# A change to a kernel

A Trainium2 kernel in raw Bass. Each change is traced through the code before it is run; then its result is given, and at the end why.

## The inputs

From the reference program:

~~~python
kernel_name = 'mk_flamingo_gated_d2_seqx_r4_a7a548'
~~~

The reference program's inputs, by name, type and shape:

~~~text
x: float32 [16, 256, 256]
ctx_1024: float32 [16, 256, 256]
g_xattn: float32 [2]
g_ffn: float32 [2]
L0_xattn_igate_w: float32 [8, 768]
L0_xattn_igate_b: float32 [8]
L0_xattn_fgate_w: float32 [8, 768]
L0_xattn_fgate_b: float32 [8]
L0_xattn_ln_scale: float32 [256]
L0_ffn_W_fc: float32 [1024, 256]
L0_ffn_b_fc: float32 [1024]
L0_ffn_A_fc: float32 [16, 256]
L0_ffn_B_fc: float32 [1024, 16]
L0_ffn_W_proj: float32 [256, 1024]
L0_ffn_b_proj: float32 [256]
L0_ffn_A_proj: float32 [16, 1024]
L0_ffn_B_proj: float32 [256, 16]
L1_xattn_Wq: float32 [256, 256]
L1_xattn_Wkv: float32 [256, 512]
L1_xattn_Wc: float32 [256, 256]
L1_ffn_router_w: float32 [256, 8]
L1_ffn_router_b: float32 [8]
L1_ffn_w1: float32 [8, 256, 512]
L1_ffn_b1: float32 [8, 512]
L1_ffn_w2: float32 [8, 512, 256]
L1_ffn_b2: float32 [8, 256]
L1_ffn_sw1: float32 [2, 256, 512]
L1_ffn_sb1: float32 [2, 512]
L1_ffn_sw2: float32 [2, 512, 256]
L1_ffn_sb2: float32 [2, 256]
~~~

## The kernel

This version passes the check below. Parts that the changes do not touch are left out, as marked.

~~~python
from contextlib import ExitStack
import numpy as np
import concourse.bass as bass
from concourse import mybir
from concourse.alu_op_type import AluOpType as ALU
F32 = mybir.dt.float32
F32R = mybir.dt.float32r
BF16 = mybir.dt.bfloat16
ACT = mybir.ActivationFunctionType
AX = mybir.AxisListType
RMAX = bass.bass_isa.ReduceOp.max
P = 128
# ... lines 13 to 21 left out
def after(engine, semaphore, value):
    if not isinstance(value, int) or value > 0:
        engine.wait_ge(semaphore, value)
# ... lines 25 to 28 left out
def cleared_semaphores(nc, ctx, prefix):
# ... lines 30 to 32 left out
    def semaphore(name):
# ... lines 34 to 64 left out
    B, S, D, H = 16, 256, 256, 8
    DH = D // H
    J = S // P
    LO = 32
    HALF = P // 2
class FirstInputs:
    def __init__(self, nc, ctx, sem, ctx_in, ctx_t, ln_scale, ln_s, m_dram):
        S, D, H, J = Mlstm.S, Mlstm.D, Mlstm.H, Mlstm.J
        self.ln_s = ln_s
        self.c_raw = ctx.enter_context(nc.sbuf_tensor("a_c_raw0", [P, J, D], F32))
        self.kt = ctx.enter_context(nc.sbuf_tensor("a_kt0", [P, J, S], F32))
# ... lines 76 to 89 left out
        for some, loaded in self.halves():
# ... lines 91 to 103 left out
        for some, loaded in self.halves():
# ... lines 105 to 109 left out
class LoraWeights:
    LATE = 2
    BANKS = 4
    def __init__(self, nc, ctx, w_fc_t, rank):
        self.ctx = ctx
        def sb(name, shape, dt=F32R):
            return ctx.enter_context(nc.sbuf_tensor("b_" + name, shape, dt))
        self.R, self.D, self.FF = rank, 256, w_fc_t.shape[2]
        self.KD, self.KF = self.D // P, self.FF // P
# ... lines 119 to 141 left out
    def hold_banks(self, nc):
        self.banks = self.ctx.enter_context(nc.psum_tensor("b_banks", [P, self.BANKS, 512], F32))
# ... lines 144 to 178 left out
class GateRows:
    HALVES = 2
    LAST = 2
    def __init__(self, nc, ctx, sem, tok_all, ident, m_dram):
        B, S, H, J = Mlstm.B, Mlstm.S, Mlstm.H, Mlstm.J
        def sb(name, shape):
            return ctx.enter_context(nc.sbuf_tensor("ar_" + name, shape, F32))
# ... lines 186 to 200 left out
    def place(self, queue, n, source, placed):
        H, S, LO = Mlstm.H, Mlstm.S, Mlstm.LO
        for at, dst in ((0, self.f), (LO, self.gate_i)):
            for b in range(2):
                row = H * (2 * n + b)
                at_b = Mlstm.HALF * b + at
                queue.dma_start(dst[row:row + H, :], source[at_b:at_b + H, :]).then_inc(placed, 16)
# ... lines 208 to 242 left out
        rows, done = ((self.a, self.a_done), (self.thr, self.thr_done))[i]
# ... lines 244 to 259 left out
    B, S, H, J = Mlstm.B, Mlstm.S, Mlstm.H, Mlstm.J
# ... lines 261 to 264 left out
        sem = cleared_semaphores(nc, ctx, "a_")
        first = FirstInputs(nc, ctx, sem, ctx_in, ctx_t, ln_scale, lora.ln_s, m_dram)
        rows = GateRows(nc, ctx, sem, tok_all, ident, m_dram)
# ... lines 268 to 271 left out
def mlstm_gates(nc, src, x_all, tanh_g, ident, half_neg, ctx_t, gate_w, gate_b, qt_all, rows, lora, first):
    B, S, D, H, J, LO, HALF = Mlstm.B, Mlstm.S, Mlstm.D, Mlstm.H, Mlstm.J, Mlstm.LO, Mlstm.HALF
    T = 2 * J
    TOK = T * P
    STEPS = B // 2
    R, G = lora.R, lora.G
    with ExitStack() as ctx:
        def sb(name, shape, dt=F32):
            return ctx.enter_context(nc.sbuf_tensor("ag_" + name, shape, dt))
        def bank(name, shape):
            return ctx.enter_context(nc.psum_tensor("ag_" + name, shape, F32))
        sem = cleared_semaphores(nc, ctx, "ag_")
# ... lines 284 to 286 left out
        kt = [sb(f"kt{u}", [P, 2, TOK]) for u in range(STEPS)]
# ... lines 288 to 320 left out
        def _(sync):
# ... lines 322 to 325 left out
            def place(n):
                sync.wait_ge(rows_done, n + 1)
                place_rows(sync, n)
# ... lines 329 to 408 left out
        def _(dve):
# ... lines 410 to 447 left out
            def split_down():
# ... lines 449 to 457 left out
                hi, lo = [lora.w2[:, :, D + R * k:D + R * (k + 1)] for k in range(2)]
# ... lines 459 to 534 left out
def mlstm_heads(nc, sem, x_all, tanh_g, ident, half_neg, ctx_in, ctx_t, qt_all, m_dram, tok_all, rows, lora, first):
    B, S, D, H, DH, J = Mlstm.B, Mlstm.S, Mlstm.D, Mlstm.H, Mlstm.DH, Mlstm.J
    SCALE = float(DH) ** -0.5
    W = S + P
    R = 2
# ... lines 540 to 550 left out
    with ExitStack() as ctx:
        def sb(name, shape, dt=F32):
            return ctx.enter_context(nc.sbuf_tensor("a_" + name, shape, dt))
        ln_s = first.ln_s
        c_raw = [first.c_raw, sb("c_raw1", [P, J, D])]
        kt = [first.kt, sb("kt1", [P, J, S])]
# ... lines 557 to 609 left out
        def _(pool):
# ... lines 611 to 626 left out
            def update_x(n):
# ... lines 628 to 630 left out
                for j in range(J):
                    pool.wait_ge(scaled, J * n + j + 1)
                    xs = x_all[:, J * n + j, :]
# ... lines 634 to 700 left out
        def _(dve):
# ... lines 702 to 704 left out
            def weigh(n, h):
                k = n * H + h
                dve.wait_ge(qk_done, k + PAIR)
                dve.wait_ge(decay_done, 2 * (k + PAIR))
                after(dve, cv_done, k + PAIR - CR)
                at, banks = slice(h, h + PAIR), slice(h % QUAD, h % QUAD + PAIR)
                dve.scalar_tensor_tensor(out=c_mat[:, at, :], in0=qk[:, banks, 0:W], scalar=SCALE, in1=decay[:, at, :],
                                         op0=ALU.mult, op1=ALU.mult).then_inc(c_done, PAIR)
# ... lines 713 to 795 left out
        def _(pe):
            def scores(n, c):
                u = n % R
                cols = slice(n * S, (n + 1) * S)
                for i in range(QUAD):
                    after(pe, c_done, n * H + QUAD * (c - 1) + i + 1)
                    rows = slice(DH * i, DH * (i + 1))
                    pe.matmul(qk[:, i, 0:S], kt[u][rows, c, 0:P], qt_all[rows, c, cols], start=True, stop=True)
                for i in range(QUAD):
                    rows = slice(DH * i, DH * (i + 1))
                    pe.matmul(qk[:, i, S:W], kt[u][rows, c, P:S], qt_all[rows, c, n * S + P:(n + 1) * S],
                              start=True, stop=True).then_inc(qk_done, 1)
# ... lines 808 to 868 left out
class AttnInputs:
    J, S, D, H = 2, 256, 256, 16
# ... lines 871 to 874 left out
    Q_PARTS, K_PARTS = ("hi", "hi", "lo"), ("hi", "lo", "hi")
    def __init__(self, nc, ctx, kept, t):
        def sb(name, shape, dt=F32):
            return ctx.enter_context(nc.sbuf_tensor("c_" + name, shape, dt, side="right"))
        J, S, D = self.J, self.S, self.D
# ... lines 880 to 886 left out
        self.q_split = {part: sb(f"q_{part}", [P, 2, S], F32R) for part in ("hi", "lo")}
        self.k_split = {part: sb(f"k_{part}", [P, 2, S], F32R) for part in ("hi", "lo")}
        self.q_placed, self.k_placed, self.minus_placed = [kept.enter_context(nc.semaphore(f"c_{k}_placed0")) for k in ("q", "k", "minus")]
    def place(self, queue, split, parts, part, dst, placed):
        for r in range(self.PARTS):
            for k in range(2):
                if parts[r] == part:
                    row = self.HALF * k + r
                    queue.dma_start(dst[row:row + self.K3 - r:self.PARTS, :, :].bitcast(F32),
                                    split[part][:, k, :].bitcast(F32)).then_inc(placed, 16)
# ... lines 897 to 900 left out
def phase_lora_ffn(nc, x_all, tanh_g, ident, half_neg, passed, lora, attn):
    D, FF, G, WIDE = lora.D, lora.FF, lora.G, lora.WIDE
    T = 4
    TOK = T * P
    CHUNKS = x_all.shape[1] // T
    KD, KF = D // P, FF // P
    HR = 3
    GR = 2
    EARLY = 5
    LAST = T - 1
    HT = lora.late_hn.shape[1]
    with ExitStack() as ctx:
        def sb(name, shape, dt=F32):
            return ctx.enter_context(nc.sbuf_tensor("b_" + name, shape, dt))
        def bank(name, shape):
            return ctx.enter_context(nc.psum_tensor("b_" + name, shape, F32))
        sem = cleared_semaphores(nc, ctx, "b_")
# ... lines 918 to 929 left out
        hid = [lora.banks[:, i, :] for i in range(HR)]
# ... lines 931 to 939 left out
        gelu_hi = sem("gelu_hi")
        gelu_lo = sem("gelu_lo")
        y_done, x_added, x_biased = sem("y_done"), sem("x_added"), sem("x_biased")
# ... lines 943 to 1028 left out
        def _(pool):
# ... lines 1030 to 1034 left out
            def bias_x(n):
                pool.wait_ge(z_done, n * T + T)
                for t in range(T):
                    xs = x_all[:, n * T + t, :]
# ... lines 1039 to 1044 left out
            def late_update():
# ... lines 1046 to 1049 left out
                for t in range(HT):
                    pool.wait_ge(h_scaled, t + 1)
                    xs = x_all[:, CHUNKS * T - HT + t, :]
# ... lines 1053 to 1072 left out
            pool.tensor_scalar(a_rstd[:], a_mv[:, :, 1], LN_EPS, None, ALU.add).then_inc(a_var_eps, 1)
# ... lines 1074 to 1078 left out
        def _(dve):
# ... lines 1080 to 1105 left out
            def split_gelu(n, m):
                dve.wait_ge(gelu_hi, n * KF + m + 1)
# ... lines 1108 to 1110 left out
            def add_x(n, t):
                dve.wait_ge(y_done, n * T + t + 1)
                dve.wait_ge(x_biased, n * T + T)
                xs = x_all[:, n * T + t, :]
                dve.scalar_tensor_tensor(out=xs, in0=y[t][:, 0:D], scalar=lora.scale[:, 1:2], in1=xs,
                                         op0=ALU.mult, op1=ALU.add).then_inc(x_added, 1)
# ... lines 1117 to 1196 left out
            dve.tensor_tensor(attn.k_split["lo"][:], halves(K_BANK), attn.k_split["hi"][:], ALU.subtract).then_inc(a_k_lo_done, 1)
            first_norm(range(attn.J, AT))
            dve.wait_ge(a_q_hi_done, 1)
            dve.scalar_tensor_tensor(out=attn.q_split["lo"][:], in0=halves(Q_BANK), scalar=attn.SCALE, in1=attn.q_split["hi"][:],
                                     op0=ALU.mult, op1=ALU.subtract).then_inc(a_q_lo_done, 1)
# ... lines 1202 to 1217 left out
        def _(pe):
# ... lines 1219 to 1229 left out
            def base(n, m):
                if m >= HR:
                    pe.wait_ge(gelu_hi, n * KF + m + 1 - HR)
                lora.base(pe, hid[m % HR], m)
            def raised(m):
                lora.raised(pe, hid[m % HR], m).then_inc(hid_done, 1)
            def hidden(n, tail):
                for m in range(KF):
                    base(n, m)
                    if m == 0:
                        pe.wait_ge(low_lo_done, n + 1)
                    raised(m)
                    if tail and m == 1:
                        turn_low2(n - 1)
                    if tail and m == 3:
                        close(n - 1)
# ... lines 1246 to 1254 left out
            def outputs(n):
                transpose_z(n + 1, 0)
                pe.wait_ge(gelu_lo, GR + n * KF + EARLY)
                for t in range(T):
                    pe.wait_ge(x_added, n * T + t + 1)
                    for m in range(EARLY):
                        product(t, m)
                transpose_z(n + 1, 1)
                pe.wait_ge(gelu_lo, GR + n * KF + KF)
                for t in range(T):
                    for m in range(EARLY, KF):
                        mm = product(t, m)
                    mm.then_inc(sums_done, 1)
                    if t == 1:
                        lower(n + 1)
# ... lines 1270 to 1275 left out
            def first_keys():
                pe.wait_ge(gelu_hi, CHUNKS * KF - 2)
# ... lines 1278 to 1285 left out
            def first_queries():
                pe.wait_ge(gelu_hi, CHUNKS * KF - 1)
# ... lines 1288 to 1295 left out
            def outputs_last(n):
                first_rows()
                pe.wait_ge(gelu_lo, GR + n * KF + EARLY)
                for t in range(LAST):
                    pe.wait_ge(x_added, n * T + t + 1)
                    for m in range(EARLY):
                        product(t, m)
                    if t == 0:
                        first_keys()
                first_queries()
                pe.wait_ge(gelu_lo, GR + n * KF + KF)
                for t in range(LAST):
                    for m in range(EARLY, KF):
                        mm = product(t, m)
                    mm.then_inc(sums_done, 1)
                pe.wait_ge(x_added, n * T + T)
                for m in range(KF):
                    mm = product(LAST, m)
                    if m == KF // 2:
                        turn_low2(n, range(LAST))
                mm.then_inc(sums_done, 1)
                close(n, range(LAST))
                turn_low2(n, range(LAST, T))
                close(n + 1, range(LAST, T))
            def turn_low2(n, some=range(T)):
                pe.wait_ge(low2_kept, n * T + some.stop)
# ... lines 1322 to 1324 left out
            def close(n, some=range(T)):
                pe.wait_ge(low2_lo_done, n + 1)
                for t in some:
                    pe.matmul(y[t][:, 0:D], low2[:, t * P:(t + 1) * P], up[:, FF:FF + D], start=False, stop=True,
                              skip_group_check=True).then_inc(y_done, 1)
# ... lines 1330 to 1335 left out
class RoutedRows:
    TILES = 4
    EARLY = 3
    E, KD, FF = 8, 2, 512
    def __init__(self, nc, ctx, router_w, w1_in):
        def sb(name, shape, dt=F32R):
            return ctx.enter_context(nc.sbuf_tensor("d_" + name, shape, dt))
# ... lines 1343 to 1347 left out
        self.banks = [ctx.enter_context(nc.psum_tensor(f"d_bank{i}", [P, 512], F32)) for i in range(self.EARLY)]
# ... lines 1349 to 1351 left out
def phase_attention(nc, x_all, ident, half_neg, attn, routed):
    B, S, D, H = 16, 256, 256, 16
    DH = D // H
    J = S // P
    HALF, PARTS, K3, SCALE = attn.HALF, attn.PARTS, attn.K3, attn.SCALE
    PAIRS = H // 2
# ... lines 1358 to 1361 left out
    R = 3
# ... lines 1363 to 1366 left out
    Q_PARTS, K_PARTS = attn.Q_PARTS, attn.K_PARTS
    PLACED = 16 * 2 * PARTS
    with ExitStack() as ctx:
        def sb(name, shape, dt=F32):
            return ctx.enter_context(nc.sbuf_tensor("c_" + name, shape, dt))
        sem = cleared_semaphores(nc, ctx, "c_")
# ... lines 1373 to 1375 left out
        q_split, k_split = attn.q_split, attn.k_split
        va = [sb(f"va{i}", [P, J, H, OSLOT]) for i in range(R)]
        qt = [attn.qt0] + [sb(f"qt{i}", [P, PAIRS, S], F32R) for i in range(1, R)]
        kt = [attn.kt0] + [sb(f"kt{i}", [P, PAIRS, S], F32R) for i in range(1, R)]
# ... lines 1380 to 1386 left out
        def pb(name, shape):
            return ctx.enter_context(nc.psum_tensor("c_" + name, shape, F32))
# ... lines 1389 to 1410 left out
        k_done, k_hi_done, k_lo_done = sem("k_done"), sem("k_hi_done"), sem("k_lo_done")
        v_done, va_done = sem("v_done"), sem("va_done")
        q_placed = [attn.q_placed] + [sem(f"q_placed{i}") for i in range(1, R)]
        k_placed = [attn.k_placed] + [sem(f"k_placed{i}") for i in range(1, R)]
# ... lines 1415 to 1418 left out
        o_turned, rden_done, y_done, y_turned = sem("o_turned"), sem("rden_done"), sem("y_done"), sem("y_turned")
# ... lines 1420 to 1428 left out
        def _(sync):
# ... lines 1430 to 1432 left out
            def place_k(n):
                after(sync, t_done, H * (n - R + 1))
                sync.wait_ge(k_hi_done, n + 1)
                attn.place(sync, k_split, K_PARTS, "hi", kt[n % R], k_placed[n % R])
                sync.wait_ge(k_lo_done, n + 1)
                attn.place(sync, k_split, K_PARTS, "lo", kt[n % R], k_placed[n % R])
            def place_q(n):
                after(sync, t_done, H * (n - R + 1))
                sync.wait_ge(q_hi_done, n + 1)
                attn.place(sync, q_split, Q_PARTS, "hi", qt[n % R], q_placed[n % R])
                sync.wait_ge(q_lo_done, n + 1)
                attn.place(sync, q_split, Q_PARTS, "lo", qt[n % R], q_placed[n % R])
            def place_maxima(n):
                sync.wait_ge(m_row_done, n + 1)
                for k in range(2):
                    row = HALF * k + K3
                    sync.dma_start(qt[n % R][row:row + 2, :, :].bitcast(F32),
                                   m_row[2 * PAIRS * k:2 * PAIRS * (k + 1), :].bitcast(F32)).then_inc(m_placed[n % R], 16)
            load(2)
# ... lines 1452 to 1458 stand in the diff
            for n in range(B):
                if n + 2 < B:
                    place_q(n + 2)
# ... lines 1462 to 1468 left out
                if n + 3 < B:
                    place_k(n + 3)
        @block.gpsimd
        def _(pool):
            def split_context(n):
                after(pool, c_loaded[n % CR], 16 * (n // CR))
                after(pool, v_done, n)
# ... lines 1476 to 1478 left out
            def rstds(n):
                pool.wait_ge(mv_done, J * n + J)
                after(pool, z_done, J * n)
                pool.tensor_scalar(rstd[:], mean_var[:, :, 1], LN_EPS, None, ALU.add).then_inc(var_eps, 1)
# ... lines 1483 to 1501 left out
            pool.tensor_scalar(d_rstd[:], d_mv[:, :, 1], LN_EPS, None, ALU.add).then_inc(d_var_eps, 1)
# ... lines 1503 to 1505 left out
        def _(act):
# ... lines 1507 to 1509 left out
            def split_k(n):
                act.wait_ge(k_done, n + 1)
                if n >= 1:
                    act.wait_ge(k_placed[(n - 1) % R], PLACED * ((n - 1) // R + 1))
                act.activation(k_split["hi"][:], odd_bank(n)[:], ACT.Copy).then_inc(k_hi_done, 1)
            def split_q(n):
# ... lines 1516 to 1518 left out
                act.activation(q_split["hi"][:], even_bank(n)[:], ACT.Copy, scale=SCALE).then_inc(q_hi_done, 1)
            def keep_values(n):
                act.wait_ge(v_done, n + 1)
# ... lines 1522 to 1545 left out
            for done in (q_hi_done, k_hi_done, zt_hi_done):
                act.sem_inc(done, 1)
            act.activation(primed[:], half_neg[:, 0:1], ACT.Exp).then_inc(primed_done, 1)
            split_zt(1)
            act.wait_ge(built, R)
# ... lines 1551 to 1556 stand in the diff
            split_k(2)
            for n in range(B):
                for s in range(PAIRS):
                    exps(n, s)
# ... lines 1561 to 1581 left out
        def _(dve):
# ... lines 1583 to 1598 left out
            def split_k(n):
                dve.wait_ge(k_hi_done, n + 1)
                dve.tensor_tensor(k_split["lo"][:], odd_bank(n)[:], k_split["hi"][:], ALU.subtract).then_inc(k_lo_done, 1)
            def split_q(n):
                dve.wait_ge(q_hi_done, n + 1)
                dve.scalar_tensor_tensor(out=q_split["lo"][:], in0=even_bank(n)[:], scalar=SCALE, in1=q_split["hi"][:],
                                         op0=ALU.mult, op1=ALU.subtract).then_inc(q_lo_done, 1)
            def maxima(n, p):
                for k in range(2):
                    h = n * H + 2 * p + k
                    dve.wait_ge(s_done, h + 1)
                    dve.tensor_reduce(mx[n % 2][:, :, k, p:p + 1], s_ps[h % SB], AX.X, ALU.max).then_inc(max_done, 1)
# ... lines 1611 to 1616 left out
            def divide(n, half):
# ... lines 1618 to 1623 left out
                dve.tensor_tensor(y[:, :, half * P:(half + 1) * P].rearrange("p j (h d) -> p j h d", d=DH), turned[:, :, :, 0:DH],
                                  rden[:, half].unsqueeze(3).to_broadcast([P, J, H // 2, DH]), ALU.mult).then_inc(y_done, 1)
# ... lines 1626 to 1628 left out
            def add_x(n):
                dve.wait_ge(out_done, n + 1)
                xs = x_all[:, J * n:J * n + J, :]
                dve.tensor_tensor(xs, xs, odd_bank(n)[:], ALU.add).then_inc(x_done, 1)
            def routed_stats(some):
                dve.wait_ge(x_done, 2)
                for t in some:
                    dve.bn_stats(d_stats[:, t, :], x_all[:, t, :]).then_inc(d_stats_done, 1)
                for t in some:
                    dve.wait_ge(d_stats_done, t + 1)
                    dve.bn_aggr(d_mv[:, t, :], d_stats[:, t, :]).then_inc(d_mv_done, 1)
            def routed_norm(some):
                dve.wait_ge(d_rstd_done, 1)
                for t in some:
# ... lines 1643 to 1646 left out
                dve.tensor_tensor(routed.zt_lo[r], d_zt_ps[r], routed.zt_hi[r], ALU.subtract).then_inc(d_zt_lo_done, 1)
            for done in (stats_done, mv_done, z_done):
                dve.sem_inc(done, FIRST * J)
            for done in (q_lo_done, k_lo_done, zt_lo_done):
# ... lines 1651 to 1666 stand in the diff
            split_k(2)
            for n in range(B):
                for s in range(PAIRS):
                    if s == 4 and n >= 1:
# ... lines 1671 to 1673 left out
                    n_max, p_max = divmod(n * PAIRS + s + LEAD, PAIRS)
                    if n_max < B:
                        maxima(n_max, p_max)
                        if p_max == PAIRS - 1:
# ... lines 1678 to 1703 left out
        def _(pe):
            def transpose_z(n):
                pe.wait_ge(z_done, J * n + J)
                after(pe, k_lo_done, min(n, 2))
# ... lines 1708 to 1712 left out
            def project_k(n):
                pe.wait_ge(ct_lo_done, n + 1)
                after(pe, va_done, min(n, 2))
                after(pe, y_done, 2 * (n - 3) + 1)
# ... lines 1717 to 1722 left out
            def project_q(n):
                pe.wait_ge(zt_lo_done, n + 1)
                for k in range(2):
                    cols = slice(k * P, (k + 1) * P)
                    for c in range(2):
# ... lines 1728 to 1741 stand in the diff
                    pe.wait_ge(q_placed[u], PLACED * (n // R + 1))
                    pe.wait_ge(k_placed[u], PLACED * (n // R + 1))
                first = n * H + 2 * p
                after(pe, max_done, first + 2 - SB)
                for j in range(J):
                    for k in range(2):
                        rows = slice(HALF * k, HALF * k + K3)
                        mm = pe.matmul(s_ps[(first + k) % SB][:, j, :], qt[u][rows, p, j * P:(j + 1) * P], kt[u][rows, p, :],
                                       start=True, stop=True)
                        if j == J - 1:
                            mm.then_inc(s_done, 1)
            def turn_max(n):
                pe.wait_ge(m_tok_done, n + 1)
                pe.wait_ge(zt_lo_done, min(n + 3, FIRST))
                pe.wait_ge(k_lo_done, min(n + 2, 3))
# ... lines 1757 to 1761 left out
            def shifted_scores(n, p):
# ... lines 1763 to 1769 left out
                for i in range(J):
                    for k in range(2):
                        rows = slice(HALF * k, HALF * k + K_MAX)
                        mm = pe.matmul(t_bank(n, p, k)[:, i, :], kt[u][rows, p, i * P:(i + 1) * P], qt[u][rows, p, :], start=True, stop=True)
# ... lines 1774 to 1787 left out
            def turn_outputs(n, half):
# ... lines 1789 to 1792 left out
                else:
                    pe.wait_ge(y_done, 2 * n + 1)
                    pe.wait_ge(k_lo_done, min(n + 4, B))
# ... lines 1796 to 1799 left out
            def turn_y(n):
                pe.wait_ge(y_done, 2 * n + 2)
# ... lines 1802 to 1832 left out
                    three_passes(pe, routed.banks[m][:, 0:S], (routed.w1_hi[:, c, cols], routed.w1_lo[:, c, cols]),
                                 (routed.zt_hi[0][:, c, :], routed.zt_lo[0][:, c, :]), c == 0, c == routed.KD - 1)
            for done in (q_done, k_done, zt_done):
                pe.sem_inc(done, 1)
# ... lines 1837 to 1852 stand in the diff
            for p in range(LEAD - PAIRS):
                scores(1, p)
            pe.wait_ge(attn.minus_placed, 32)
            pe.wait_ge(minus_placed, 32 * (R - 1))
            for n in range(B):
                for s in range(PAIRS):
                    if n < B - 1 or s == 0:
                        shifted_scores(n, s)
                    if n == B - 1 and s + 1 < PAIRS:
                        shifted_scores(n, s + 1)
                    n_max, p_max = divmod(n * PAIRS + s + LEAD, PAIRS)
                    if n_max < B:
                        scores(n_max, p_max)
# ... lines 1866 to 1869 left out
                    if s == 3 and n + 2 < B:
                        project_v(n + 2)
# ... lines 1872 to 1895 left out
def moe_sizes(x_all, router_w, w2_in):
    class S:
        D, E, NE, FF = 256, router_w.shape[2], w2_in.shape[0], w2_in.shape[2] * P
        TILES = x_all.shape[1]
        T = 2
        TOK = T * P
        CHUNKS = TILES // T
        KD, KF = D // P, FF // P
        TOP = 2
# ... lines 1905 to 1909 left out
def phase_moe(nc, x_all, tanh_g, ident, half_neg, passed, routed, router_w, router_b, w1_in, b1_in, w2_in, b2_in, out):
# ... lines 1911 to 1914 left out
    with ExitStack() as ctx:
        def sb(name, shape, dt=F32):
            return ctx.enter_context(nc.sbuf_tensor("d_" + name, shape, dt))
        sem = cleared_semaphores(nc, ctx, "d_")
        class M:
            prob = sb("prob", [P, S.TILES, S.TOP])
# ... lines 1921 to 1923 left out
            half_tanh = sb("half_tanh", [P, 1])
# ... lines 1925 to 1934 left out
            banks = routed.banks + [ctx.enter_context(nc.psum_tensor(f"d_bank{i}", [P, 512], F32)) for i in range(routed.EARLY, 8)]
# ... lines 1936 to 1966 left out
def moe_route(nc, S, M, ctx, sem_of, x_all, tanh_g, ident, half_neg, routed, w1_in, router_b, b1_in, w2_in, z_rows, zt_kept):
    E, NE, KD, KF, FF, D, T, TOK, TOP = S.E, S.NE, S.KD, S.KF, S.FF, S.D, S.T, S.TOK, S.TOP
    TILES, CHUNKS = S.TILES, S.CHUNKS
    HR, GR = 3, 4
# ... lines 1971 to 1975 left out
    GT = 4 * T
# ... lines 1977 to 1981 left out
    def sb(name, shape, dt=F32):
        return ctx.enter_context(nc.sbuf_tensor("dr_" + name, shape, dt))
    def sem(name):
        return sem_of("r_" + name)
# ... lines 1986 to 2024 left out
    with nc.sbuf_tensor("dr_z", [P, TILES - routed.TILES, D], F32) as z:
# ... lines 2026 to 2039 left out
    hid_done, gelu_hi, gelu_full, gelu_lo = sem("hid_done"), sem("gelu_hi"), sem("gelu_full"), sem("gelu_lo")
    y_done, x_added = sem("y_done"), sem("x_added")
# ... lines 2042 to 2050 left out
    def on_sync(sync):
# ... lines 2052 to 2094 left out
        for half in range(2):
            sync.wait_ge(scattered[half], 16 * TILES * TOP // 2)
# ... lines 2097 to 2100 left out
    def on_gpsimd(pool):
        def rstds(q):
            pool.wait_ge(mv_done, PT * (q + 1))
            pool.tensor_scalar(rstd[q % NR][:], mean_var[q % NR][:, :, 1], LN_EPS, None, ALU.add).then_inc(var_eps, 1)
            pool.wait_ge(var_eps, q + 1)
            pool.tensor_tensor(rstd[q % NR][:], rstd[q % NR][:], half_neg[:, 0:PT], ALU.pow).then_inc(rstd_done, 1)
        def scatter(i):
            group, place = i // GT, i % GT
# ... lines 2109 to 2111 left out
            pool.wait_ge(gelu_hi, KF * (2 * group + 3) + apart)
# ... lines 2113 to 2137 left out
    def on_scalar(act, turn_experts):
# ... lines 2139 to 2145 left out
        def hidden(n, m):
            act.wait_ge(hid_done, n * KF + m + 1)
            after(act, gelu_lo, n * KF + m + 1 - GR)
            if m == 0:
                after(act, y_done, n - 1)
            act.activation(g_full[:, m % GR, :], hid_bank(n, m)[:, 0:TOK], ACT.Gelu, bias=b1[:, E, m:m + 1]).then_inc(gelu_full, 1)
            act.activation(g_hi[n % 2][:, m, :], hid_bank(n, m)[:, 0:TOK], ACT.Gelu, bias=b1[:, E, m:m + 1]).then_inc(gelu_hi, 1)
# ... lines 2153 to 2188 left out
    def on_vector(dve, turn_experts):
# ... lines 2190 to 2207 left out
        def hidden(n, m):
            dve.wait_ge(gelu_hi, n * KF + m + 1)
            dve.wait_ge(gelu_full, n * KF + m + 1)
            dve.tensor_tensor(g_lo[n % 2][:, m, :], g_full[:, m % GR, :], g_hi[n % 2][:, m, :], ALU.subtract).then_inc(gelu_lo, 1)
        def output(n):
            dve.wait_ge(y_done, n + 1)
            xs = x_all[:, T * n:T * (n + 1), :]
            dve.scalar_tensor_tensor(out=xs, in0=y_bank(n, n % 2), scalar=M.half_tanh[:, 0:1], in1=xs, op0=ALU.mult, op1=ALU.add).then_inc(x_added, 1)
# ... lines 2216 to 2228 left out
        def mark(g):
# ... lines 2230 to 2235 left out
            dve.tensor_tensor(both[g % 2][:, 0:GT, :], pick[:, :, 0, :], pick[:, :, 1, :], ALU.add).then_inc(both_done, 1)
# ... lines 2237 to 2287 left out
        def prepare_biases():
            dve.tensor_scalar(M.half_tanh[:], tanh_g[:, 3:4], 1.0 / (NE - E), None, ALU.mult).then_inc(ready, 1)
# ... lines 2290 to 2345 left out
    def on_tensor(pe, turn_experts):
# ... lines 2347 to 2374 left out
        def hidden(n, m):
            if m == 0:
                if n < DIRECT:
                    pe.wait_ge(zt_lo_done, n + 1)
                else:
                    pe.wait_ge(zt_loaded[n % 2], 16 * ((n - DIRECT) // 2 + 1))
            after(pe, gelu_hi, n * KF + m + 1 - HR)
            tokens = (zt_hi[n], zt_lo[n]) if n < DIRECT else (zt_in[n % 2][:, 0], zt_in[n % 2][:, 1])
            multiply(hid_bank(n, m), m, tokens)
# ... lines 2384 to 2389 left out
        def hidden_late(n, u):
            pe.wait_ge(zt_loaded[u], 8 * (n - u) + (16 - 16 * ((DIRECT + 1 - u) // 2)))
            for m in range(KF):
                if isinstance(n, int) and n == MID:
                    if m < HR:
                        pe.wait_ge(gelu_hi, MID * KF - (MID * KF - 1 - m) % HR)
                    else:
                        pe.wait_ge(pos_done, GROUPS - 1)
                else:
                    pe.wait_ge(gelu_hi, KF * n + (m + 1 - KF))
                multiply(M.banks[m], m, (zt_in[u][:, 0], zt_in[u][:, 1]))
        def output(n, u):
# ... lines 2402 to 2417 left out
            mm.then_inc(y_done, 1)
# ... lines 2419 to 2456 left out
    stage.gelu_lo, stage.y_done, stage.x_added, stage.exp_done, stage.den, stage.diff = gelu_lo, y_done, x_added, exp_done, den, diff
    return stage
def moe_experts(nc, S, M, ctx, sem_of, route, ident, passed, w1_in, w2_in, b2_in, z_rows, y_rows, zt_kept):
    E, KD, KF, FF, D, T, TOK = S.E, S.KD, S.KF, S.FF, S.D, S.T, S.TOK
    HR, AHEAD = 4, 2
    ORDER = (("load_w", 3), ("begin", 1), ("split_w", 2), ("load", 4), ("turn_in", 2), ("first", 1), ("second", 0))
    def sem(name):
        return sem_of("e_" + name)
    def one(name, shape, dt=F32):
        return ctx.enter_context(nc.sbuf_tensor(f"de_{name}", shape, dt))
# ... lines 2467 to 2476 left out
    hid = M.banks[0:HR]
# ... lines 2478 to 2486 left out
    hid_done, gelu_full, gelu_hi, gelu_lo = sem("hid_done"), sem("gelu_full"), sem("gelu_hi"), sem("gelu_lo")
    y_done, y_copied = sem("y_done"), sem("y_copied")
# ... lines 2489 to 2513 left out
    def on_sync(sync):
# ... lines 2515 to 2525 left out
        def store(i, u):
            if isinstance(i, int) and i == LAST_TILE - 1:
                sync.wait_ge(hid_done, KF * LAST_TILE)
                for n in (1, 2):
                    load_kept(n)
            if isinstance(i, int) and i == AHEAD:
                sync.dma_start(s1_raw, w1_in[S.NE - 1, :, 0:KD * FF].rearrange("p (c f) -> p c f", c=KD)).then_inc(last_loaded, 16)
                load_kept(0)
            if isinstance(i, int) and i == LAST_TILE - 2:
                sync.wait_ge(last_lo, 1)
                sync.dma_start(s2_raw, w2_in[S.NE - 1]).then_inc(last_loaded, 16)
            sync.wait_ge(y_copied, i + 1)
            sync.dma_start(y_rows[bass.ds(i * TOK, TOK), :].rearrange("(t p) d -> p t d", p=P), ys[u][:]).then_inc(stored[u], 16)
# ... lines 2539 to 2542 left out
    def on_gpsimd(pool):
# ... lines 2544 to 2558 left out
        def share_bias():
            shared = out_bias[:, E, :]
            pool.wait_ge(bias_loaded, 16)
            for e in range(E + 1, S.NE):
                pool.tensor_tensor(shared, shared, out_bias[:, e, :], ALU.add).then_inc(bias_shared, 1)
# ... lines 2564 to 2566 left out
            for e in range(E):
                pool.tensor_tensor(out_bias[:, e, :], out_bias[:, e, :], shared, ALU.add).then_inc(bias_shared, 1)
        pipeline(pool, S.PAIR_TILES, ORDER, {"split_w": split_w, "load": load})
    def on_scalar(act):
# ... lines 2571 to 2573 left out
        def gelu(i, u, m):
            act.wait_ge(hid_done, KF * i + m + 1)
            after(act, gelu_lo, KF * (i - 1) + m + 1)
            if m == 0:
                if prepared(i):
                    act.wait_ge(route.gelu_lo, KF * S.CHUNKS)
                    act.wait_ge(route.y_done, S.CHUNKS - 1 + i)
                after(act, y_done, i - 1)
            act.activation(g_full[:, m, :], hid[m][:, 0:TOK], ACT.Gelu, bias=bias[u][:, m:m + 1]).then_inc(gelu_full, 1)
            act.activation(g_hi[u][:, m, :], hid[m][:, 0:TOK], ACT.Gelu, bias=bias[u][:, m:m + 1]).then_inc(gelu_hi, 1)
# ... lines 2584 to 2594 left out
    def on_vector(dve):
# ... lines 2596 to 2603 left out
        def low_part(i, u, m):
            dve.wait_ge(gelu_hi, KF * i + m + 1)
# ... lines 2606 to 2615 left out
        def second(i, u):
            if isinstance(i, int) and i == LAST_TILE - 2:
                split_last(0, M.s1_lo, s1_raw, M.s1_hi)
            dve.wait_ge(y_done, i + 1)
# ... lines 2620 to 2623 left out
            dve.tensor_tensor(ys[u][:], y_ps[u], out_bias[:, bass.ds(e, 1), :].broadcast_to([P, T, D]), ALU.add).then_inc(y_copied, 1)
# ... lines 2625 to 2627 left out
    def on_tensor(pe):
# ... lines 2629 to 2631 left out
        def hidden(i, u, m):
            after(pe, gelu_hi, KF * (i - 1) + m + 1)
            for c in range(KD):
                cols = slice(FF * c + P * m, FF * c + P * (m + 1))
                mm = three_passes(pe, hid[m][:, 0:TOK], (w_hi[u][:, cols], w_lo[u][:, cols]),
                                  (zt_hi[u][:, c, :], zt_lo[u][:, c, :]), c == 0, c == KD - 1)
            mm.then_inc(hid_done, 1)
        def begin(i, u):
# ... lines 2640 to 2644 left out
            hidden(i, u, 0)
        def first(i, u):
            for m in range(1, KF):
                hidden(i, u, m)
        def second(i, u):
# ... lines 2650 to 2655 left out
            for t in range(T):
                cols = slice(t * P, (t + 1) * P)
                for m in range(KF):
                    hi, lo = [w[:, bass.ds(e, 1), m, :].rearrange("p e f -> p (e f)") for w in (M.w2_hi, M.w2_lo)]
                    mm = three_passes(pe, y_ps[u][:, t, :], (g_hi[u][:, m, cols], g_lo[u][:, m, cols]), (hi, lo), m == 0, m == KF - 1)
            mm.then_inc(y_done, 1)
# ... lines 2662 to 2666 left out
    stage.gelu_lo, stage.y_done, stage.y_copied = gelu_lo, y_done, y_copied
    return stage
def moe_combine(nc, S, M, sem_of, route, experts, x_all, tanh_g, zt_kept, y_rows, out):
    E, NE, KD, KF, FF, D, T, TOK, TOP = S.E, S.NE, S.KD, S.KF, S.FF, S.D, S.T, S.TOK, S.TOP
    CHUNKS = S.CHUNKS
# ... lines 2672 to 2677 stand in the diff
    b1, w1_hi, w1_lo, w2_hi, w2_lo = M.b1, M.s1_hi, M.s1_lo, M.s2_hi, M.s2_lo
    g_full, g_hi, g_lo = M.g_full, M.g_hi, M.g_lo
    rows = [M.w2_lo[:, u].bitcast(F32) for u in range(RR)]
    hid = M.banks[0:HR]
    y = [M.banks[6 + u][:].rearrange("p (t d) -> p t d", t=T) for u in range(2)]
    gathered = [sem(f"gathered{u}") for u in range(RR)]
# ... lines 2684 to 2689 stand in the diff
            sync.wait_ge(kept_loaded[n % 2], 16 * (n // 2))
            if n >= HEAD + 2:
                sync.wait_ge(hid_done, KF * (n - 1))
            sync.dma_start(kept[n].bitcast(F32), zt_kept[n].rearrange("p k t -> p (k t)")).then_inc(kept_loaded[n % 2], 16)
# ... lines 2694 to 2699 stand in the diff
        for n in range(CHUNKS):
            if n + 2 >= HEAD + 2 and n + 2 < CHUNKS:
# ... lines 2702 to 2716 stand in the diff
    def on_scalar(act):
        act.wait_ge(experts.gelu_lo, KF * S.PAIR_TILES)
        act.wait_ge(experts.y_done, S.PAIR_TILES)
        for n in range(CHUNKS):
            for m in range(KF):
                act.wait_ge(hid_done, n * KF + m + 1)
                after(act, gelu_lo, n * KF + m + 1 - GR)
                if m == 0:
                    after(act, y_done, n - 1)
                act.activation(g_full[:, m % GR, :], hid[m % HR][:, 0:TOK], ACT.Gelu, bias=b1[:, NE - 1, m:m + 1]).then_inc(gelu_full, 1)
                act.activation(g_hi[n % 2][:, m, :], hid[m % HR][:, 0:TOK], ACT.Gelu, bias=b1[:, NE - 1, m:m + 1]).then_inc(gelu_hi, 1)
    def on_vector(dve):
        chain = Chain(dve, prob_done, 4)
        chain.begin(0)
        def probabilities():
            second = M.prob[:, :, 1:2].rearrange("p t a -> p (t a)")
            first = M.prob[:, :, 0:1].rearrange("p t a -> p (t a)")
            dve.wait_ge(route.exp_done, 1)
            chain(dve.tensor_scalar(route.diff[:], route.den[:], 1.0, None, ALU.add))
            chain(dve.reciprocal(route.diff[:], route.diff[:]))
            chain(dve.tensor_scalar(first, route.diff[:], tanh_g[:, 3:4], None, ALU.mult))
            chain(dve.tensor_tensor(second, first, route.den[:], ALU.mult))
        def hidden(n):
            for m in range(KF):
# ... lines 2741 to 2769 stand in the diff
            for m in range(KF):
                after(pe, gelu_hi, n * KF + m + 1 - HR)
                cols = slice(m * P, (m + 1) * P)
                for c in range(KD):
                    mm = three_passes(pe, hid[m % HR][:, 0:TOK], (w1_hi[:, c, cols], w1_lo[:, c, cols]),
                                      (tokens[:, TOK * c:TOK * (c + 1)], tokens[:, TOK * (KD + c):TOK * (KD + c + 1)]), c == 0, c == KD - 1)
                mm.then_inc(hid_done, 1)
        def outputs(n, u):
            pe.wait_ge(gelu_lo, n * KF + KF)
# ... lines 2779 to 2789 stand in the diff
            hidden(n, n % 2, kept[n])
            if n == 1:
                pe.wait_ge(experts.last_lo, 2)
                pe.wait_ge(experts.y_copied, S.PAIR_TILES)
            outputs(n - 1, (n - 1) % 2)
        loops = (CHUNKS - HEAD) // 2
        for i in range(loops):
            for k in range(2):
                n = 2 * i + (HEAD + k)
                hidden(n, (HEAD + k) % 2, kept[HEAD + k])
                outputs(n - 1, (HEAD + k - 1) % 2)
        for n in range(HEAD + 2 * loops, CHUNKS + 1):
            if n < CHUNKS:
                hidden(n, n % 2, kept[n])
            outputs(n - 1, (n - 1) % 2)
# ... lines 2805 to 2817 left out
def flamingo_kernel(nc, t, out, phases="ABCD"):
    with ExitStack() as ctx:
        x_all = ctx.enter_context(nc.sbuf_tensor("x_all", [P, 32, 256], F32))
# ... lines 2821 to 2883 left out
~~~

## The check

Each version is built for the chip and then run in the instruction-level simulator with its race detector on. The run must end, and the outputs must be finite and agree with the reference within bounds. A version can fail by a data race, a semaphore race, a deadlock, NaN or inf, wrong values, a read of memory that it has not written, or a refusal by the build. The simulator fills memory that was never written with NaN and refuses most reads of bytes that still belong to an earlier tile. The race detector takes semaphore waits and drains, with what follows from them, as order. Queue order serves between TensorE's matmuls and transposes, except in the row-tile case below; on another engine it does not order a compute instruction's write after an earlier compute instruction's read, whatever the distance. It also counts as data races, when nothing orders them, two engines on one PSUM bank and 32-partition quadrant, reads included; two matmuls from different row tiles of one tiling mode into one bank and quadrant; and two Pool instructions in which different Q7 cores both read or both write the same 16 partitions, the cores being counted from each operand's start partition. A wait on an engine's compute instruction covers its earlier compute instructions. Most reads of SBUF or PSUM bytes last written under another tensor's name are refused, padding included.

## Change 1, to the kernel above

~~~diff
--- before.py
+++ after.py
@@ -1452,7 +1452,8 @@
             for i in range(1, R):
                 attn.place_minus(sync, kt[i], minus_placed)
             place_q(1)
-            place_k(1)
+            sync.wait_ge(k_lo_done, 2)
+            attn.place(sync, k_split, K_PARTS, "lo", kt[1], k_placed[1])
             load(3)
             place_maxima(0)
             place_k(2)
@@ -1551,6 +1552,8 @@
             keep_values(0)
             split_q(1)
             split_k(1)
+            act.wait_ge(k_hi_done, 2)
+            attn.place(act, k_split, K_PARTS, "hi", kt[1], k_placed[1])
             keep_values(1)
             split_zt(2)
             max_rows(0)
@@ -1651,16 +1654,15 @@
                 dve.sem_inc(done, 1)
             maxima(0, 0)
             split_zt(1)
-            maxima(0, 1)
-            maxima(0, 2)
+            for p in range(1, 4):
+                maxima(0, p)
             split_q(1)
-            maxima(0, 3)
+            maxima(0, 4)
             split_k(1)
-            maxima(0, 4)
-            maxima(0, 5)
+            for p in range(5, 7):
+                maxima(0, p)
             split_zt(2)
-            for p in range(6, PAIRS):
-                maxima(0, p)
+            maxima(0, 7)
             split_max(0)
             for p in range(LEAD - PAIRS):
                 maxima(1, p)
@@ -1728,14 +1730,15 @@
                         mm = three_passes(pe, even_bank(n)[:, k, :], (w_hi[:, c, cols], w_lo[:, c, cols]),
                                           (zt_hi[:, c, :], zt_lo[:, c, :]), c == 0, c == 1)
                 mm.then_inc(q_done, 1)
-            def project_v(n):
+            def project_v(n, some=range(J)):
                 pe.wait_ge(q_lo_done, n + 1)
-                for j in range(J):
+                for j in some:
                     cols = slice(j * P, (j + 1) * P)
                     for c in range(2):
                         mm = three_passes(pe, even_bank(n)[:, j, :], (ct_hi[:, c, cols], ct_lo[:, c, cols]),
                                           (w_hi[:, c, 2 * D:3 * D], w_lo[:, c, 2 * D:3 * D]), c == 0, c == 1)
-                mm.then_inc(v_done, 1)
+                if some.stop == J:
+                    mm.then_inc(v_done, 1)
             def scores(n, p):
                 u = n % R
                 if p == 0:
@@ -1837,16 +1840,17 @@
             scores(0, 0)
             transpose_z(1)
             scores(0, 1)
-            project_v(0)
+            project_v(0, range(1))
             scores(0, 2)
+            project_v(0, range(1, J))
+            scores(0, 3)
             project_q(1)
-            scores(0, 3)
+            scores(0, 4)
             project_k(1)
-            scores(0, 4)
+            scores(0, 5)
             project_v(1)
-            scores(0, 5)
+            scores(0, 6)
             transpose_z(2)
-            scores(0, 6)
             scores(0, 7)
             project_k(2)
             turn_max(0)
@@ -2672,6 +2676,7 @@
     HR, GR = 4, 4
     RR = 4
     HEAD = 3
+    LAST = CHUNKS - 1
     def sem(name):
         return sem_of("c_" + name)
     kept, kept_loaded = experts.kept_at, experts.kept_loaded
@@ -2684,6 +2689,8 @@
     x_stored, prob_done = sem("x_stored"), sem("prob_done")
     hid_done, gelu_hi, gelu_full, gelu_lo = sem("hid_done"), sem("gelu_hi"), sem("gelu_full"), sem("gelu_lo")
     y_done, weighed, x_added = sem("y_done"), sem("weighed"), sem("x_added")
+    last_done, last_added = sem("last_done"), sem("last_added")
+    y_last = [y[LAST % 2][:, 0, :]] + [hid[t][:, 0:D] for t in range(1, T)]
     out_tiles = out.rearrange("b (j p) d -> p (b j) d", p=P)
     def on_sync(sync):
         def load(n):
@@ -2694,6 +2701,9 @@
         def store(n):
             sync.wait_ge(x_added, n + 1)
             sync.dma_start(out_tiles[:, T * n:T * (n + 1), :], x_all[:, T * n:T * (n + 1), :]).then_inc(x_stored, 16)
+        def store_last(t):
+            sync.wait_ge(last_added, t + 1)
+            sync.dma_start(out_tiles[:, T * LAST + t, :], x_all[:, T * LAST + t, :]).then_inc(x_stored, 16)
         sync.wait_ge(experts.y_done, S.PAIR_TILES)
         for n in range(HEAD, HEAD + 2):
             load(n)
@@ -2702,15 +2712,16 @@
                 load(n + 2)
             if n >= 1:
                 store(n - 1)
-        store(CHUNKS - 1)
-        sync.wait_ge(x_stored, 16 * CHUNKS)
+        for t in range(T):
+            store_last(t)
+        sync.wait_ge(x_stored, 16 * (CHUNKS - 1 + T))
     def on_gpsimd(pool):
         for u in range(2):
             pool.wait_ge(experts.stored[u], 16 * ((S.PAIR_TILES + 1 - u) // 2))
         for n in range(CHUNKS):
             after(pool, weighed, T * TOP * (n - RR + 1))
             for t in range(T):
-                after(pool, gelu_hi, KF * n + (KF // T) * t - 1)
+                after(pool, gelu_hi, KF * n + (KF // T) * (t if n < LAST else 0) - 1)
                 for k in range(TOP):
                     pool.indirect_dma_start(rows[n % RR][:, t * TOP + k, :], None, y_rows,
                                             bass.IndirectOffsetOnAxis(ap=M.pos[:, T * n + t, k:k + 1], axis=0)).then_inc(gathered[n % RR], 16)
@@ -2741,29 +2752,42 @@
                 dve.wait_ge(gelu_hi, n * KF + m + 1)
                 dve.wait_ge(gelu_full, n * KF + m + 1)
                 dve.tensor_tensor(g_lo[n % 2][:, m, :], g_full[:, m % GR, :], g_hi[n % 2][:, m, :], ALU.subtract).then_inc(gelu_lo, 1)
+        def weigh_one(n, k, t):
+            dve.wait_ge(gathered[n % RR], 16 * T * TOP * (n // RR + 1))
+            if k > 0:
+                dve.wait_ge(weighed, T * (TOP * n + k))
+            xs = x_all[:, T * n + t, :]
+            dve.scalar_tensor_tensor(out=xs, in0=rows[n % RR][:, t * TOP + k, :], scalar=M.prob[:, T * n + t, k:k + 1], in1=xs,
+                                     op0=ALU.mult, op1=ALU.add).then_inc(weighed, 1)
         def weigh(n):
-            dve.wait_ge(gathered[n % RR], 16 * T * TOP * (n // RR + 1))
             for k in range(TOP):
-                if k > 0:
-                    dve.wait_ge(weighed, T * (TOP * n + k))
                 for t in range(T):
-                    xs = x_all[:, T * n + t, :]
-                    dve.scalar_tensor_tensor(out=xs, in0=rows[n % RR][:, t * TOP + k, :], scalar=M.prob[:, T * n + t, k:k + 1], in1=xs,
-                                             op0=ALU.mult, op1=ALU.add).then_inc(weighed, 1)
+                    weigh_one(n, k, t)
+        def outputs_last(t):
+            dve.wait_ge(weighed, T * TOP * CHUNKS)
+            dve.wait_ge(last_done, t + 1)
+            xs = x_all[:, T * LAST + t, :]
+            dve.scalar_tensor_tensor(out=xs, in0=y_last[t], scalar=M.half_tanh[:, 0:1], in1=xs, op0=ALU.mult,
+                                     op1=ALU.add).then_inc(last_added, 1)
         def outputs(n):
             dve.wait_ge(weighed, T * TOP * (n + 1))
             dve.wait_ge(y_done, n + 1)
             xs = x_all[:, T * n:T * (n + 1), :]
             dve.scalar_tensor_tensor(out=xs, in0=y[n % 2], scalar=M.half_tanh[:, 0:1], in1=xs, op0=ALU.mult,
                                      op1=ALU.add).then_inc(x_added, 1)
-        for n in range(CHUNKS + 1):
-            if n < CHUNKS:
-                hidden(n)
+        for n in range(CHUNKS):
+            hidden(n)
             if n == 0:
                 probabilities()
+            if 1 <= n < LAST:
+                weigh(n - 1)
+            if n == LAST - 1:
+                weigh(n)
             if n >= 1:
-                weigh(n - 1)
                 outputs(n - 1)
+        weigh(LAST)
+        for t in range(T):
+            outputs_last(t)
     def on_tensor(pe):
         def hidden(n, u, tokens):
             pe.wait_ge(kept_loaded[u], 16 + 8 * (n - u))
@@ -2779,11 +2803,14 @@
             after(pe, x_added, n - 1)
             for t in range(T):
                 cols = slice(t * P, (t + 1) * P)
-                out_y = y[u][:, t, :]
+                out_y = y_last[t] if n == LAST else y[u][:, t, :]
                 for m in range(KF):
                     mm = three_passes(pe, out_y, (g_hi[u][:, m, cols], g_lo[u][:, m, cols]),
                                       (w2_hi[:, m, :], w2_lo[:, m, :]), m == 0, m == KF - 1)
-            mm.then_inc(y_done, 1)
+                if n == LAST:
+                    mm.then_inc(last_done, 1)
+            if n < LAST:
+                mm.then_inc(y_done, 1)
         pe.wait_ge(experts.last_lo, 1)
         hidden(0, 0, kept[0])
         for n in range(1, HEAD):
~~~

### Trace

1. Hunks in order.
 - sync start of attention: `place_k(1)` becomes the "lo" half only, on `kt[1]`, `k_placed[1]`.
 - scalar start: the "hi" half is issued there, after `k_hi_done` 2.
 - vector start: maxima and splits are reordered.
 - `project_v` gains `some`; `v_done` comes only from the last part.
 - tensor start: `project_v(0)` is cut in two and the later items are shifted.
 - combine: `LAST`, semaphores `last_done` and `last_added`, and `y_last` on `y[1][:,0,:]` and `hid[1][:,0:D]`.
 - sync: `store_last`, and a new final count.
 - pool: a changed gate for the last gather.
 - vector: `weigh_one`, `outputs_last`, and a changed loop.
 - tensor: the last outputs go to `y_last`.

2. Does splitting the placement of keys 1 lose an increment or a wait? One `place` per part issues the DMAs whose `parts[r] == part`. "hi" and "lo" together give 2*PARTS DMAs, 16 each, which is PLACED. The readers wait for the full sum: PE `k_placed[u], PLACED * (n // R + 1)` = PLACED at n=1, and scalar `k_placed[(n - 1) % R], PLACED * (...)` = PLACED in `split_k(2)`. The Trainium skill warns that only a full count says data landed when DMAs share a semaphore, and no intermediate value is waited for. The next use of `k_placed[1]` is `place_k(4)`, gated by `t_done` at 2H. Those products follow PE's wait on the first count, so the two rounds cannot mix.

3. Source of the "hi" half: `k_hi_done` holds 1 from `act.sem_inc` and becomes 2 on `split_k(1)`. `act.wait_ge(k_hi_done, 2)` thus orders the activation before the DMA reads. Overwrite: `split_k(2)` waits on `k_placed[1]` before writing "hi". Vector writes "lo" of 2 only after `k_hi_done` 3, hence after that same wait. A plain DMA from the scalar queue is HWDGE and legal, with no cast since both sides are bitcast to F32.

4. Destination `kt[1]`: `after(sync, t_done, H * (1 - R + 1))` was negative and waited for nothing, so nothing is lost. Scalar has passed `act.wait_ge(built, R)` earlier. The rows are `row:row + K3 - r:PARTS`, below row K3 of each half. What `place_minus` writes is left out, but sync never waited for its completion before `place_k(1)` in the printed lines either. The hi and lo rows differ by r, so they are disjoint.

5. Which banks do q, k, v and z use? The definitions are left out. The waits fit two alternating banks: `project_k(n)` waits `va_done` min(n,2), and `transpose_z(n)` waits `k_lo_done` min(n,2). Taking `odd_bank(n)` as the bank of V(n-1): V0 in bank a, q1 in bank b after `zt_lo_done` 2, k1 in a after `va_done` 1, v1 in b after `q_lo_done` 2, z2 in a after `k_lo_done` 2, k2 in b after `va_done` 2. The new tensor order keeps this sequence: v0, q1, k1, v1, z2, k2. Every guard sits inside the functions.

6. Is the split V(0) harmful to accumulation? j=0 finishes its six-pass group before j=1 starts with start at c==0. The latter clears bits, not data, per the Trainium skill's PSUM page, and j=0 adds no more. `some.stop` is 1 for `range(1)`, so no increment; it is 2 for `range(1, J)`, so `v_done` becomes 1 once. The later calls use the default range and increment once each. Scalar `keep_values(0)` sees both halves complete.

7. Deadlock at attention start. Vector: m0, zt1, m1..m3, q1, m4, k1, m5, m6, zt2, m7. Tensor: s0, z1, s1, v0a, s2, v0b, s3, q1, s4, k1, s5, v1, s6, z2, s7. Each vector item follows its producer in the same relative place. `scores(0,p)` needs `max_done` 2p+2-SB; even at SB=2 that is m0..m(p-1). For s4 this is m3, which precedes `split_q(1)`. For s5 it is m4, before `split_k(1)`. For s7 it is m6, before `split_zt(2)`. Scalar order: v0, q1, k1, place, v1, zt2. It matches tensor order, and the new wait depends only on the activation just before it. `project_k(1)` needs `ct_lo_done` 2, whose pool work waits `v_done` 1, given at v0b, earlier on PE. No cycle appears.

8. Combine constants: TILES=32, T=2, CHUNKS=16, LAST=15, KF=4, HR=4. The tensor tail: loops=(16-3)//2=6 covers n=3..14, then n=15 gives hidden(15), outputs(14); n=16 gives outputs(15, 1). `y_done` ends at 15. Its users: scalar `n - 1` at n=15 wants 14, vector `n + 1` for n=14 wants 15. Both are reachable.

9. Is bank 1 free when `y_last[1]` is written? hidden(15) m=1 wrote `hid[1]`, and scalar read it twice. PE waits `gelu_lo, n*KF+KF` = 64. Vector made that after `gelu_hi` and `gelu_full` reached 64, so both reads are done. Bank 7 for `y_last[0]`: its last reader is vector outputs(13), and `after(pe, x_added, n - 1)` = 14 covers it. Vector outputs(14) reads bank 6, so it does not meet PE.

10. While PE writes bank 1 for t=1, vector reads bank 7 for t=0 after `last_done` 1. Different banks, so no collision. `outputs_last(1)` waits `last_done` 2. Each out AP is 256 fp32 columns in one bank, and the vector instruction has one PSUM tensor input, `y_last[t]`, with xs in SBUF. Those are legal.

11. Vector loop. n=0: hidden(0), probabilities. n=1: hidden(1), weigh(0), outputs(0). n=14: hidden(14), weigh(13), weigh(14), outputs(13). n=15: hidden(15), outputs(14), which wants `weighed` 60; weigh(14) gave exactly that. Then weigh(15) reaches 64 and `outputs_last` wants `T*TOP*CHUNKS` = 64. Each chunk is weighed once, and the k=1 pass waits T*(2n+1), the full k=0 pass.

12. Could weigh(14) at n=14 wait on something behind it? Pool gather 14 wants `weighed` 44, given by weigh(10), and `gelu_hi` 55 and 57; hidden(14) has passed 60. Gather 15 wants `weighed` 48 and `gelu_hi` 59 for both t, also met. Its buffer rows[3] was last read by weigh(11), which 48 covers. PE needs x_added 13 for outputs(14), given at n=13. No cycle.

13. Stores: sync's loop stores 0..14, then two tile stores for 30 and 31, each after its own `last_added`. The total is 17 DMAs, and the wait is 16*(15+2)=272. Slices `[:, T*LAST+t, :]` match [P, 256] on both sides. Two more semaphores are taken; the total in use sits in left-out lines.

14. Weighing. Riskiest is the reuse of `hid[1]` for the last output, closed by `pe.wait_ge(gelu_lo, n * KF + KF)`; next is the shared `k_placed[1]`, closed by full-count waits. No fault was traced. The remaining doubt is in unseen bank definitions and semaphore totals. Forecast: the version should pass.

Verdict before the run: it passes the check (chance of passing: 85 in 100).

### Result

The version passed the check. It also gave the right result on a Trainium2 chip.

## Why change 1 passed

A near version deadlocked:

~~~text
DeadlockException: Deadlock detected!
simulate(): machine quiescent with 6 timeline(s) still parked — deadlock:
  Core 0: DVE waits for an instruction of its own.
  The program has branches, so an instruction said to be still to come may never run.
  Core 0: DVE is stuck at I-14352 (TensorScalarPtr, kernel.py:2762): d_c_weighed (Sem193) is 60 and must be >= 62. DVE I-14352 (TensorScalarPtr, kernel.py:2762) would add 1, but DVE is stuck at it; 1 more instruction would add to it.
[cut]
~~~

From that version to this one:

~~~diff
--- before.py
+++ after.py
@@ -2750,6 +2750,4 @@
         def hidden(n):
             for m in range(KF):
-                if n == LAST and m % 2 == 1:
-                    weigh_one(n - 1, m // 2 // T, m // 2 % T)
                 dve.wait_ge(gelu_hi, n * KF + m + 1)
                 dve.wait_ge(gelu_full, n * KF + m + 1)
@@ -2784,7 +2782,9 @@
             if 1 <= n < LAST:
                 weigh(n - 1)
+            if n == LAST - 1:
+                weigh(n)
+            if n >= 1:
                 outputs(n - 1)
         weigh(LAST)
-        outputs(LAST - 1)
         for t in range(T):
             outputs_last(t)
~~~

The change moves the weighing of the next-to-last chunk, and there the kernel could most easily have broken. Each chunk needs all T*TOP = 4 increments of `weighed`. The second-choice pass waits for `T * (TOP * n + k)`, a total over all earlier chunks. In the passing version `weigh(n - 1)` covers chunks 0 to 13, reaching 56. At `n == LAST - 1` the added `weigh(n)` brings it to 60, which is what `outputs(14)` wants. `weigh(LAST)` then waits for 62 after its own two increments and ends at 64.

The near version instead called `weigh_one(n - 1, m // 2 // T, m // 2 % T)` only at odd m inside `hidden(LAST)`. With KF = 4 these are m = 1 and 3, giving (k, t) = (0, 0) and (0, 1). Pass k = 1 of chunk 14 was never issued. The count was 56 + 2 = 58, then 60 after chunk 15's first pass, while its k = 1 pass needed `T * (30 + 1)` = 62. That is the message: "is 60 and must be >= 62", with one more instruction behind it on the same queue. The arithmetic comes from the code, and the message confirms it.

The last outputs into `hid[1]` are safe through `pe.wait_ge(gelu_lo, n * KF + KF)` = 64.

The trace in hindsight. Step 11 decided it: 56 after chunk 13, 60 after `weigh(14)`, 64 at the end, each chunk weighed once. Steps 9 and 12 close the bank reuse and the gather's gates. Step 5 rests on bank definitions that are left out, step 4 partly on an unseen `place_minus`, and step 7 partly on unseen pool work. The result settles those doubts for this version, the semaphore total of step 13 included. The chip run gave the right result but does not by itself prove every order.

To carry over. When a software-pipelined loop's last trips are peeled or spread over inner steps, count that every (chunk, k, t) item is still issued exactly once with the real trip count, and compare the running total with each cumulative wait.
